# A change to a kernel

A Trainium2 kernel in Tile for eight cores. Each change is traced through the code before it is run; then its result is given, and at the end why.

## The inputs

From the reference program:

~~~python
kernel_name = 'mk_adj_resnorm_d2_adj_r2_5b0937'
~~~

The reference program's inputs, by name, type and shape, before any split over the cores:

~~~text
x: bfloat16 [16, 512, 128]
adj: bfloat16 [512, 512]
L0_gnn_W1: bfloat16 [256, 128]
L0_gnn_b1: bfloat16 [256]
L0_gnn_g1: bfloat16 [256]
L0_gnn_be1: bfloat16 [256]
L0_gnn_W2: bfloat16 [128, 256]
L0_gnn_b2: bfloat16 [128]
L0_gnn_g2: bfloat16 [128]
L0_gnn_be2: bfloat16 [128]
L1_gnn_alpha_train: bfloat16 [512]
L1_gnn_w: bfloat16 [128, 128]
L1_gnn_d: bfloat16 [128]
L1_gnn_fc_in_w: bfloat16 [128, 128]
L1_gnn_fc_in_b: bfloat16 [128]
~~~

## The kernel

This version passes the check below.

~~~python
import concourse.bass as bass
import concourse.tile as tile
from concourse import mybir
from math import comb
BF = mybir.dt.bfloat16
F32 = mybir.dt.float32
ALU = mybir.AluOpType
ACT = mybir.ActivationFunctionType
AX = mybir.AxisListType
EPS = 1e-5
DT = 0.125
SH = 0.125
GROUPS = [list(range(8))]
def input_shard_spec():
    return {"x": (("core_a", "core_b", "hbm"), None, None)}
def kernel(tc, ins, outs):
    nc = tc.nc
    out = outs[0]
    V, S, P, T = nc.vector, nc.scalar, nc.gpsimd, nc.tensor
    with tc.sbuf_pool(name="c", bufs=1) as sb, tc.psum_pool(name="pm", bufs=8) as pm:
        def st(shape, dt, name):
            return sb.tile(shape, dt, name=name)
        def bank(nm, dt=F32):
            return pm.tile([128, 512 if dt == F32 else 1024], dt, name=nm, tag="bank")
        wn = st([128, 128], BF, "wn")
        vec = st([8, 128], BF, "vec")
        al = st([128, 4], BF, "al")
        A = st([128, 4, 512], BF, "A")
        X = st([128, 2, 512], BF, "X")
        w1n = st([128, 2, 128], BF, "w1n")
        w2n = st([128, 256], BF, "w2n")
        fcw = st([128, 128], BF, "fcw")
        ident = st([128, 128], BF, "ident")
        ident2 = st([128, 128], BF, "ident2")
        dI = st([128, 128], BF, "dI")
        ones = st([128, 128], BF, "ones")
        mones = st([128, 1], BF, "mones")
        Cb = st([128, 128], BF, "Cb")
        ex1 = st([128, 2, 3], F32, "ex1")
        ex2 = st([128, 3], F32, "ex2")
        ev1 = st([128, 8, 6], F32, "ev1")
        ev2 = st([128, 8, 3], F32, "ev2")
        GX2 = st([128, 8, 4, 64], BF, "GX2")
        GX3 = st([128, 8, 4, 64], BF, "GX3")
        G3 = st([128, 4, 512], BF, "G3")
        every = [st([128, 8, 512], BF, f"every{b}") for b in range(2)]
        pid = nc.tensor.partition_id()
        coefs = sorted({comb(k, j) for k in range(8) for j in range(k + 1)})
        sid = {c: st([128, 128], BF, f"sid{c}") for c in coefs + [9]}
        fcs = {c: st([128, 128], BF, f"fcs{c}") for c in sorted({comb(8, j) for j in range(9)})}
        with tc.collective(replica_groups=GROUPS, shared_outs=[ev1[:], ev2[:], GX2[:], GX3[:], every[0][:], every[1][:]], sems=6) as cc, \
                tc.manual_schedule():
            S.preload_act_table_set("natural_log_exp_and_others")
            adj = ins["adj"].rearrange("(p k) m -> p k m", k=4)
            nc.sync.dma_start(A[:, 0:2, :], adj[:, 0:2, :])
            nc.scalar.dma_start(A[:, 2:4, :], adj[:, 2:4, :])
            nc.sync.dma_start(X[:], ins["x"].rearrange("b (p k) d -> p b (k d)", k=4))
            nc.sync.dma_start(w1n[:], ins["L0_gnn_W1"].rearrange("(c p) d -> p c d", c=2))
            nc.sync.dma_start(al[:], ins["L1_gnn_alpha_train"].rearrange("(p k) -> p k", k=4))
            nc.sync.dma_start(wn[:], ins["L1_gnn_w"][:, :])
            nc.sync.dma_start(vec[4:5, :], ins["L1_gnn_d"][:].unsqueeze(0))
            nc.sync.dma_start(vec[0:2, :], ins["L0_gnn_g1"].rearrange("(c p) -> c p", c=2))
            nc.sync.dma_start(vec[2:4, :], ins["L0_gnn_be1"].rearrange("(c p) -> c p", c=2))
            nc.sync.dma_start(vec[5:6, :], ins["L1_gnn_fc_in_b"][:].unsqueeze(0))
            nc.sync.dma_start(vec[6:7, :], ins["L0_gnn_g2"][:].unsqueeze(0))
            nc.sync.dma_start(vec[7:8, :], ins["L0_gnn_be2"][:].unsqueeze(0))
            V.memset(ones[:], 1.0)
            V.memset(mones[:], -1.0)
            V.memset(ex1[:], 1.0)
            V.memset(ex2[:], 1.0)
            eps = st([128, 1], F32, "eps")
            V.memset(eps[:], EPS)
            shb = st([128, 1], F32, "shb")
            V.memset(shb[:], SH)
            P.affine_select(out=ident[:], in_=ones[:], compare_op=ALU.is_equal, fill=0.0, base=0,
                            pattern=[[-1, 128]], channel_multiplier=1)
            nc.gpsimd.dma_start(fcw[:], ins["L1_gnn_fc_in_w"][:, :])
            nc.gpsimd.dma_start(w2n[:], ins["L0_gnn_W2"][:, :])
            wide = ones[:].unsqueeze(1).to_broadcast([128, 4, 128])
            warm_bank = bank("warm0")
            def warm(n):
                for _ in range(n):
                    T.matmul(warm_bank[:], lhsT=ones[:], rhs=wide, start=True, stop=True)
            warm(5)
            A4 = A[:].rearrange("p k (q j) -> p k j q", j=4)
            rs = st([128, 4], F32, "rs")
            junkA = st([128, 512], BF, "junkA")
            Ad = st([128, 4, 128], BF, "Ad")
            dps = bank("dps")
            ats = [bank(f"at{j}", BF) for j in range(4)]
            V.tensor_scalar(Cb[:], ident[:], 1.0 / 128, None, ALU.subtract)
            V.tensor_scalar(dI[:], ident[:], DT, None, ALU.mult)
            V.tensor_scalar(ident2[:], ident[:], 2.0, None, ALU.mult)
            sl = list(sid)
            for c in sl[:10]:
                V.tensor_scalar(sid[c][:], Cb[:], DT * c, None, ALU.mult)
            for k in range(4):
                P.affine_select(out=Ad[:, k, :], in_=A4[:, k, k, :], compare_op=ALU.is_equal, fill=0.0, base=0,
                                pattern=[[-1, 128]], channel_multiplier=1)
                if k % 2 == 0:
                    S.activation(junkA[:], A[:, k, :], ACT.Copy, accum_out=rs[:, k:k + 1])
                else:
                    V.tensor_reduce(rs[:, k:k + 1], A[:, k, :], AX.X, ALU.add)
            first = [True]
            def colsum(k):
                for j in range(4):
                    T.matmul(dps[:, j:j + 1], lhsT=A4[:, k, j, :], rhs=ones[:, 0:1], start=first[0], stop=False,
                             skip_group_check=True)
                    first[0] = False
            def tposeA(j, k):
                T.transpose(ats[j][:, k * 128:(k + 1) * 128], A4[:, k, j, :], ident[:])
            for k in range(2):
                colsum(k)
                for j in range(4):
                    tposeA(j, k)
            for k in range(2, 4):
                colsum(k)
            for j in range(4):
                T.matmul(dps[:, j:j + 1], lhsT=Ad[:, j, :], rhs=mones[:], start=False, stop=True, skip_group_check=True)
            for j in range(4):
                for k in range(2, 4):
                    tposeA(j, k)
            deg = st([128, 4], F32, "deg")
            dinv = st([128, 4], F32, "dinv")
            V.scalar_tensor_tensor(deg[:], dps[:, 0:4], 1.0, rs[:], ALU.add, ALU.add)
            S.activation(deg[:], deg[:], ACT.Ln)
            S.activation(dinv[:], deg[:], ACT.Exp, scale=-0.5)
            AT = st([128, 4, 512], BF, "AT")
            S.copy(AT[:, 0, :], ats[0][:, 0:512])
            ab = st([128, 4], F32, "ab")
            S.activation(ab[:], al[:], ACT.Exp, scale=-1.0)
            S.copy(AT[:, 1, :], ats[1][:, 0:512])
            S.copy(AT[:, 2, :], ats[2][:, 0:512])
            Xs = st([128, 2, 4, 128], BF, "Xs")
            Xv = X[:].rearrange("p b (k d) -> p b k d", k=4)
            dR = st([128, 4, 128], BF, "dR")
            for k in range(4):
                V.tensor_scalar(Xs[:, 0, k, :], Xv[:, 0, k, :], dinv[:, k:k + 1], None, ALU.mult)
            V.tensor_copy(AT[:, 3, :], ats[3][:, 0:512])
            for k in range(4):
                V.tensor_scalar(dR[:, k, :], ident[:], dinv[:, k:k + 1], None, ALU.mult)
            V.tensor_scalar(ab[:], ab[:], 1.0, 2.0 / DT, ALU.add, ALU.mult)
            for k in range(4):
                V.tensor_scalar(Xs[:, 1, k, :], Xv[:, 1, k, :], dinv[:, k:k + 1], None, ALU.mult)
            V.reciprocal(ab[:], ab[:])
            G = st([128, 4, 512], BF, "G")
            G4 = G[:].rearrange("p k (q j) -> p k j q", j=4)
            for k in range(4):
                P.tensor_tensor(A4[:, k, k, :], A4[:, k, k, :], ident[:], ALU.subtract)
            for k in (3, 2):
                P.tensor_scalar(G[:, k, :], A[:, k, :], ab[:, k:k + 1], None, ALU.mult)
            drow = st([128, 512], F32, "drow")
            aggT = st([128, 2, 512], BF, "aggT")
            wT = st([128, 128], BF, "wT")
            w1T = st([128, 256], BF, "w1T")
            tp = bank("tp", BF)
            T.transpose(tp[:, 256:384], w1n[:, 0, :], ident[:])
            T.transpose(tp[:, 384:512], w1n[:, 1, :], ident[:])
            T.transpose(tp[:, 0:128], wn[:], ident[:])
            S.copy(w1T[:], tp[:, 256:512])
            agg = [bank("agg0")]
            def agg_id(b):
                for j in range(4):
                    T.matmul(agg[b][:, j * 128:(j + 1) * 128], lhsT=Xs[:, b, j, :], rhs=ident[:],
                             start=(j == 0), stop=False, skip_group_check=True)
            def agg_mm(b, j):
                T.matmul(agg[b][:], lhsT=Xs[:, b, j, :], rhs=AT[:, j, :], start=False, stop=(j == 3), skip_group_check=True)
            agg_id(0)
            for j in range(4):
                agg_mm(0, j)
            drp = bank("drp")
            T.matmul(drp[:], lhsT=ones[:], rhs=dR[:].rearrange("p k q -> p (k q)"), start=True, stop=True)
            S.copy(drow[:], drp[:])
            for k in (0, 1):
                S.activation(G[:, k, :], A[:, k, :], ACT.Copy, scale=ab[:, k:k + 1])
            V.tensor_tensor(aggT[:, 0, :], agg[0][:], drow[:], ALU.mult)
            agg.append(bank("agg1"))
            agg_id(1)
            for j in range(4):
                agg_mm(1, j)
            h1 = {}
            bs = st([128, 2, 2, 6], F32, "bs")
            def do_w1(b):
                for c in range(2):
                    h1[c, b] = bank(f"h1{c}{b}")
                    T.matmul(h1[c, b][:], lhsT=w1T[:, c * 128:(c + 1) * 128], rhs=aggT[:, b, :], start=True, stop=True)
            do_w1(0)
            V.tensor_tensor(aggT[:, 1, :], agg[1][:], drow[:], ALU.mult)
            s512 = st([128, 2], F32, "s512")
            junk1 = st([128, 512], BF, "junk1")
            S.activation(junk1[:], h1[0, 0][:], ACT.Copy, accum_out=s512[:, 0:1])
            S.activation(junk1[:], h1[0, 0][:], ACT.Square, accum_out=s512[:, 1:2])
            V.bn_stats(bs[:, 1, 0, :], h1[1, 0][:])
            do_w1(1)
            tv = bank("tv", BF)
            T.transpose(tv[:, 0:8], vec[:], ident[0:8, 0:8])
            T.transpose(tv[:, 512:640], w2n[:, 0:128], ident[:])
            T.transpose(tv[:, 640:768], w2n[:, 128:256], ident[:])
            xtp = bank("xtp", BF)
            for b in range(2):
                for k in range(4):
                    T.transpose(xtp[:, b * 512 + k * 128:b * 512 + (k + 1) * 128], Xv[:, b, k, :], ident[:])
            V.bn_stats(bs[:, 0, 1, :], h1[0, 1][:])
            b3 = st([128, 9], F32, "b3")
            nm = st([128, 1], F32, "nm")
            V.memset(b3[:, 0:1], 512.0)
            V.tensor_scalar(b3[:, 1:2], s512[:, 0:1], 1.0 / 512, None, ALU.mult)
            V.tensor_scalar(nm[:], s512[:, 0:1], -1.0 / 512, None, ALU.mult)
            V.tensor_copy(b3[:, 3:9], bs[:, 0, 1, :])
            V.scalar_tensor_tensor(b3[:, 2:3], nm[:], s512[:, 0:1], s512[:, 1:2], ALU.mult, ALU.add)
            V.bn_stats(bs[:, 1, 1, :], h1[1, 1][:])
            V.bn_aggr(ex1[:, 0, 1:3], b3[:])
            V.bn_aggr(ex1[:, 1, 1:3], bs[:, 1].rearrange("p b s -> p (b s)"))
            inc1 = cc.remote_dma_broadcast_einops(ev1[:], ex1[:].rearrange("p c s -> p (c s)"),
                                                  remote_sem=cc.sems[0], repeat="R p f -> S p R f")
            cc.wait_inc(cc.sems[0], inc1, acquire=[ev1[:]])
            vc = st([128, 8], F32, "vc")
            V.tensor_copy(vc[:], tv[:, 0:8])
            V.tensor_copy(wT[:], tp[:, 0:128])
            dc = st([128, 1], F32, "dc")
            V.tensor_scalar(dc[:], vc[:, 4:5], 0.0, 1.0, ALU.max, ALU.min)
            wTd = st([128, 128], BF, "wTd")
            V.tensor_scalar(wTd[:], wT[:], dc[:], None, ALU.mult)
            xT = st([128, 2, 512], BF, "xT")
            S.copy(xT[:].rearrange("p b n -> p (b n)"), xtp[:])
            w2T = st([128, 256], BF, "w2T")
            S.copy(w2T[:], tv[:, 512:768])
            GT = st([128, 4, 512], BF, "GT")
            gs = st([128, 2, 4, 64], BF, "gs")
            wp = bank("wp")
            T.matmul(wp[:, 0:128], lhsT=wT[:], rhs=wTd[:], start=True, stop=True)
            gts = [bank(f"gt{h}", BF) for h in range(2)]
            for h in range(2):
                for jj in range(2):
                    for k in range(4):
                        o = jj * 512 + k * 128
                        T.transpose(gts[h][:, o:o + 128], G4[:, k, h * 2 + jj, :], ident[:])
            D = st([128, 128], BF, "D")
            V.scalar_tensor_tensor(D[:], wp[:, 0:128], DT, dI[:], ALU.mult, ALU.subtract)
            S.copy(GT[:, 0:2, :].rearrange("p j n -> p (j n)"), gts[0][:])
            V.tensor_copy(GT[:, 2:4, :].rearrange("p j n -> p (j n)"), gts[1][:])
            Pq = st([128, 10, 128], BF, "Pq")
            D2 = st([128, 128], BF, "D2")
            def Pk(k):
                return Pq[:, k if k < 4 else k + 1, :]
            P.tensor_copy(Pk(0), Cb[:])
            p1 = wp
            T.matmul(p1[:, 128:256], lhsT=ident[:], rhs=Cb[:], start=True, stop=False, skip_group_check=True)
            T.matmul(p1[:, 128:256], lhsT=D[:], rhs=Cb[:], start=False, stop=True, skip_group_check=True)
            T.matmul(p1[:, 256:384], lhsT=ident2[:], rhs=D[:], start=False, stop=False, skip_group_check=True)
            T.matmul(p1[:, 256:384], lhsT=D[:], rhs=D[:], start=False, stop=True, skip_group_check=True)
            def gpow(i):
                gp = bank(f"gp{i}")
                for j in range(4):
                    for k in range(4):
                        rhs = GT[:, k, bass.ds(pid * 64, 64)] if i == 0 else gs[:, 0, k, :]
                        T.matmul(gp[:, j * 64:(j + 1) * 64], lhsT=G4[:, k, j, :], rhs=rhs, start=(k == 0), stop=(k == 3))
                return gp
            gp0 = gpow(0)
            S.copy(Pk(1), p1[:, 128:256])
            S.copy(D2[:], p1[:, 256:384])
            mv1 = st([128, 2, 2], F32, "mv1")
            s1 = st([128, 2], F32, "s1")
            t1 = st([128, 2], F32, "t1")
            for c in range(2):
                V.bn_aggr(mv1[:, c, :], ev1[:, :, 3 * c:3 * c + 3])
            S.activation(s1[:], mv1[:, :, 1], ACT.Ln, bias=eps[:])
            S.activation(s1[:], s1[:], ACT.Exp, scale=-0.5)
            S.copy(gs[:, 0, :, :].rearrange("p j c -> p (j c)"), gp0[:, 0:256])
            V.tensor_tensor(s1[:], s1[:], vc[:, 0:2], ALU.mult)
            V.scalar_tensor_tensor(t1[:, 1:2], mv1[:, 1, 0:1], s1[:, 1:2], vc[:, 3:4], ALU.mult, ALU.subtract)
            V.scalar_tensor_tensor(t1[:, 0:1], mv1[:, 0, 0:1], s1[:, 0:1], vc[:, 2:3], ALU.mult, ALU.subtract, reverse1=True)
            hT = st([128, 2, 2, 512], BF, "hT")
            o2 = {}
            bs2 = st([128, 2, 6], F32, "bs2")
            def relu(b):
                V.tensor_scalar(hT[:, 1, b, :], h1[1, b][:], s1[:, 1:2], t1[:, 1:2], ALU.mult, ALU.max)
                S.activation(hT[:, 0, b, :], h1[0, b][:], ACT.Relu, bias=t1[:, 0:1], scale=s1[:, 0:1])
            def do_w2(b):
                o2[b] = bank(f"o2{b}")
                for c in (0, 1):
                    T.matmul(o2[b][:], lhsT=w2T[:, c * 128:(c + 1) * 128], rhs=hT[:, c, b, :], start=(c == 0), stop=(c == 1))
            p2 = bank("p2")
            T.matmul(p2[:, 0:256], lhsT=ident[:], rhs=Pq[:, 0:2, :], start=True, stop=False, skip_group_check=True)
            T.matmul(p2[:, 0:256], lhsT=D2[:], rhs=Pq[:, 0:2, :], start=False, stop=True, skip_group_check=True)
            T.matmul(p2[:, 256:384], lhsT=ident2[:], rhs=D2[:], start=False, stop=False, skip_group_check=True)
            T.matmul(p2[:, 256:384], lhsT=D2[:], rhs=D2[:], start=False, stop=True, skip_group_check=True)
            gp1 = gpow(1)
            relu(0)
            do_w2(0)
            relu(1)
            S.copy(Pq[:, 2:5, :].rearrange("p k e -> p (k e)"), p2[:, 0:384])
            S.copy(gs[:, 1, :, :].rearrange("p j c -> p (j c)"), gp1[:, 0:256])
            do_w2(1)
            p3 = bank("p3")
            p3o = p3[:].rearrange("p (k e) -> p k e", k=4)
            T.matmul(p3o, lhsT=ident[:], rhs=Pq[:, 0:4, :], start=True, stop=False)
            T.matmul(p3o, lhsT=Pq[:, 4, :], rhs=Pq[:, 0:4, :], start=False, stop=True)
            V.bn_stats(bs2[:, 0, :], o2[0][:])
            S.copy(Pq[:, 5:9, :].rearrange("p k e -> p (k e)"), p3[:])
            V.bn_stats(bs2[:, 1, :], o2[1][:])
            V.bn_aggr(ex2[:, 1:3], bs2[:].rearrange("p b s -> p (b s)"))
            inc2 = cc.remote_dma_broadcast_einops(ev2[:], ex2[:], remote_sem=cc.sems[1], repeat="R p f -> S p R f")
            cc.wait_inc(cc.sems[1], inc2, acquire=[ev2[:]])
            incg2 = cc.remote_dma_broadcast_einops(GX2[:].rearrange("p r j c -> p r (j c)"), gs[:, 0].rearrange("p j c -> p (j c)"),
                                                   remote_sem=cc.sems[2], repeat="R p f -> S p R f")
            cc.wait_inc(cc.sems[2], incg2, acquire=[GX2[:]])
            incg3 = cc.remote_dma_broadcast_einops(GX3[:].rearrange("p r j c -> p r (j c)"), gs[:, 1].rearrange("p j c -> p (j c)"),
                                                   remote_sem=cc.sems[3], repeat="R p f -> S p R f")
            cc.wait_inc(cc.sems[3], incg3, acquire=[GX3[:]])
            fm = st([128, 1], F32, "fm")
            fb = st([128, 1], F32, "fb")
            V.tensor_reduce(fm[:], fcw[:], AX.X, ALU.add)
            V.tensor_scalar(fb[:], vc[:, 5:6], 1.0 / SH, None, ALU.mult)
            V.tensor_tensor(fm[:], fb[:], fm[:], ALU.subtract)
            V.tensor_scalar(fm[:], fm[:], 1.0 / 128, None, ALU.mult)
            for c in fcs:
                V.tensor_scalar(fcs[c][:], fcw[:], fm[:], float(c), ALU.add, ALU.mult)
            for c in sl[10:]:
                V.tensor_scalar(sid[c][:], Cb[:], DT * c, None, ALU.mult)
            p4 = bank("p4")
            T.matmul(p4[:, 0:128], lhsT=ident[:], rhs=Pk(4), start=True, stop=False)
            T.matmul(p4[:, 0:128], lhsT=Pq[:, 4, :], rhs=Pk(4), start=False, stop=True)
            S.copy(Pk(8), p4[:, 0:128])
            z = {}
            for b in range(2):
                for h in range(2):
                    z[b, h] = bank(f"z{b}{h}")
            for b in range(2):
                for k in range(4):
                    T.matmul(z[b, k // 2][:, (k % 2) * 128:(k % 2 + 1) * 128], lhsT=xT[:, b, k * 128:(k + 1) * 128], rhs=Cb[:],
                             start=(k % 2 == 0), stop=False, skip_group_check=True)
            M = st([128, 9, 128], BF, "M")
            def do_M(i, eng):
                mp = bank(f"mp{i}")
                for jj in range(3):
                    j = 3 * i + jj
                    o = mp[:, jj * 128:(jj + 1) * 128]
                    T.matmul(o, lhsT=fcs[comb(8, j)][:], rhs=Pk(8 - j), start=(jj == 0), stop=(j == 8), skip_group_check=True)
                    for q in range(0, 8 - j):
                        cq = comb(q + j, j)
                        if j == 0 and q == 0:
                            cq = 9
                        T.matmul(o, lhsT=sid[cq][:], rhs=Pk(q), start=False, stop=(q == 7 - j), skip_group_check=True)
                (V.tensor_copy if eng is V else S.copy)(M[:, 3 * i:3 * i + 3, :].rearrange("p j e -> p (j e)"), mp[:, 0:384])
            do_M(2, S)
            do_M(1, S)
            mv2 = st([128, 2], F32, "mv2")
            s2 = st([128, 1], F32, "s2")
            t2 = st([128, 1], F32, "t2")
            V.bn_aggr(mv2[:], ev2[:])
            S.activation(s2[:], mv2[:, 1:2], ACT.Ln, bias=eps[:])
            S.activation(s2[:], s2[:], ACT.Exp, scale=-0.5)
            V.tensor_tensor(s2[:], s2[:], vc[:, 6:7], ALU.mult)
            V.scalar_tensor_tensor(t2[:], mv2[:, 0:1], s2[:], vc[:, 7:8], ALU.mult, ALU.subtract, reverse1=True)
            oT = st([128, 2, 512], BF, "oT")
            V.tensor_scalar(oT[:, 0, :], o2[0][:], s2[:], t2[:], ALU.mult, ALU.add)
            S.activation(oT[:, 1, :], o2[1][:], ACT.Identity, bias=t2[:], scale=s2[:])
            def do_z(b):
                for k in range(4):
                    T.matmul(z[b, k // 2][:, (k % 2) * 128:(k % 2 + 1) * 128], lhsT=oT[:, b, k * 128:(k + 1) * 128], rhs=Cb[:],
                             start=False, stop=True, skip_group_check=True)
            def layernorm(zd, za, dst, shift, nm):
                nd, na = len(zd), len(za)
                ss = st([128, nd + na], F32, f"ss{nm}")
                b6 = st([128, nd, 6], F32, f"b6{nm}")
                mvd = st([128, nd, 2], F32, f"mv{nm}")
                ja = st([128, 128], BF, f"ja{nm}")
                for g in range(max(nd, na)):
                    if g < nd:
                        V.bn_stats(b6[:, g, :], zd[g])
                    if g < na:
                        S.activation(ja[:], za[g], ACT.Square, accum_out=ss[:, nd + g:nd + g + 1])
                for g in range(nd):
                    V.bn_aggr(mvd[:, g, :], b6[:, g, :])
                S.activation(ss[:, nd:nd + na], ss[:, nd:nd + na], ACT.Ln, bias=eps[:], scale=1.0 / 128)
                S.activation(ss[:, 0:nd], mvd[:, :, 1], ACT.Ln, bias=eps[:])
                S.activation(ss[:], ss[:], ACT.Exp, scale=-0.5)
                for g in range(max(nd, na)):
                    if g < nd:
                        if shift:
                            V.tensor_scalar(dst(g), zd[g], ss[:, g:g + 1], SH, ALU.mult, ALU.add)
                        else:
                            V.tensor_scalar(dst(g), zd[g], ss[:, g:g + 1], None, ALU.mult)
                    if g < na:
                        if shift:
                            S.activation(dst(nd + g), za[g], ACT.Identity, bias=shb[:], scale=ss[:, nd + g:nd + g + 1])
                        else:
                            S.activation(dst(nd + g), za[g], ACT.Copy, scale=ss[:, nd + g:nd + g + 1])
            def blk(t, i):
                return t[:, i * 128:(i + 1) * 128]
            y = st([128, 2, 4, 128], BF, "y")
            do_z(0)
            do_z(1)
            do_M(0, V)
            for b in range(2):
                layernorm([blk(z[b, 0], 0), blk(z[b, 0], 1)], [blk(z[b, 1], 0), blk(z[b, 1], 1)],
                          lambda g: y[:, b, g, :], True, f"a{b}")
            for j in range(4):
                P.tensor_copy(G3[:, j, :].rearrange("p (r c) -> p r c", r=8), GX3[:, :, j, :])
            U = st([128, 3, 2, 512], BF, "U")
            def do_u(i, b):
                up = bank(f"u{i}{b}")
                for j in range(4):
                    rhs = GT[:, j, :] if i == 1 else GX2[:, :, j, :]
                    T.matmul(up[:], lhsT=y[:, b, j, :], rhs=rhs, start=(j == 0), stop=(j == 3))
                if i == 1:
                    V.tensor_copy(U[:, i, b, :], up[:])
                else:
                    S.copy(U[:, i, b, :], up[:])
            def do_yT(b):
                yp = bank(f"yp{b}", BF)
                for k in range(4):
                    T.transpose(yp[:, k * 128:(k + 1) * 128], y[:, b, k, :], ident[:])
                V.tensor_copy(U[:, 0, b, :], yp[:, 0:512])
            Zp = {}
            Zs = {}
            def reg(stage, b, k):
                t = Zp[stage, b, k // 2]
                return blk(t, k % 2)
            def do_m(stage, b, ks=range(4)):
                for h in range(2):
                    if 2 * h in ks:
                        Zp[stage, b, h] = bank(f"Z{stage}{b}{h}")
                for k in ks:
                    for i in range(3):
                        T.matmul(reg(stage, b, k), lhsT=U[:, i, b, k * 128:(k + 1) * 128], rhs=M[:, 3 * stage + i, :],
                                 start=(k % 2 == 0 and i == 0), stop=(stage == 2 and i == 2), skip_group_check=True)
            def do_app(stage, b, ks=range(4)):
                for k in ks:
                    for j in range(4):
                        T.matmul(reg(stage, b, k), lhsT=G3[:, j, k * 128:(k + 1) * 128], rhs=Zs[stage + 1, b][:, j, :], start=False, stop=(j == 3),
                                 skip_group_check=True)
            def evac(stage, b):
                zs = Zs[stage, b] = st([128, 4, 128], BF, f"Zs{stage}{b}")
                V.tensor_copy(zs[:, 0:2, :].rearrange("p k e -> p (k e)"), Zp[stage, b, 0][:, 0:256])
                S.copy(zs[:, 2:4, :].rearrange("p k e -> p (k e)"), Zp[stage, b, 1][:, 0:256])
            o_sb = [st([128, 4, 128], BF, f"o_sb{b}") for b in range(2)]
            ov = out.rearrange("(r b) (p k) d -> p r b (k d)", b=2, k=4)
            def finish(b):
                layernorm([reg(0, b, 0), reg(0, b, 1)], [reg(0, b, 2), reg(0, b, 3)], lambda g: o_sb[b][:, g, :], False, f"b{b}")
                inc = cc.remote_dma_broadcast_einops(every[b][:], o_sb[b][:].rearrange("p k d -> p (k d)"),
                                                     remote_sem=cc.sems[4 + b], repeat="R p f -> S p R f")
                cc.wait_inc(cc.sems[4 + b], inc, acquire=[every[b][:]])
            def store(b):
                nc.sync.dma_start(ov[:, 0:4, b, :], every[b][:, 0:4, :])
                nc.sync.dma_start(ov[:, 4:8, b, :], every[b][:, 4:8, :])
            do_u(1, 0)
            do_yT(0)
            do_u(2, 0)
            do_u(1, 1)
            do_m(2, 0)
            evac(2, 0)
            do_yT(1)
            do_u(2, 1)
            do_m(1, 0)
            do_app(1, 0)
            evac(1, 0)
            do_m(2, 1)
            evac(2, 1)
            do_m(0, 0)
            do_app(0, 0)
            finish(0)
            do_m(1, 1)
            do_app(1, 1)
            evac(1, 1)
            do_m(0, 1)
            do_app(0, 1)
            finish(1)
            store(0)
            store(1)
~~~

## The check

Each version is built for the chip and then run in the instruction-level simulator with its race detector on. The run must end, and the outputs must be finite and agree with the reference within bounds. A version can fail by a data race, a semaphore race, a deadlock, NaN or inf, wrong values, a read of memory that it has not written, or a refusal by the build. The simulator fills memory that was never written with NaN and refuses most reads of bytes that still belong to an earlier tile. Tile gives a tile its slot at its first write; tiles of one tag take their slots in the order in which the code first writes them, while other ready work may be reordered; a deadlock over slots is found when the kernel is built. The race detector takes semaphore waits and drains, with what follows from them, as order. Queue order serves between TensorE's matmuls and transposes, except in the row-tile case below; on another engine it does not order a compute instruction's write after an earlier compute instruction's read, whatever the distance. It also counts as data races, when nothing orders them, two engines on one PSUM bank and 32-partition quadrant, reads included; two matmuls from different row tiles of one tiling mode into one bank and quadrant; and two Pool instructions in which different Q7 cores both read or both write the same 16 partitions, the cores being counted from each operand's start partition. A wait on an engine's compute instruction covers its earlier compute instructions. Most reads of SBUF or PSUM bytes last written under another tensor's name are refused, padding included.

## Change 1, to the kernel above

~~~diff
--- before.py
+++ after.py
@@ -1,6 +1,8 @@
 import concourse.bass as bass
 import concourse.tile as tile
 from concourse import mybir
+from concourse.kernels.custom_comms.operand import DstId, get_peer_info, remote_transfer
+from concourse.libnrt import ArmIdentity
 from math import comb
 BF = mybir.dt.bfloat16
 F32 = mybir.dt.float32
@@ -11,6 +13,7 @@
 DT = 0.125
 SH = 0.125
 GROUPS = [list(range(8))]
+BY_LOGICAL = {ArmIdentity(k, n=128).logical: ArmIdentity(k, n=128).pa for k in range(128)}
 def input_shard_spec():
     return {"x": (("core_a", "core_b", "hbm"), None, None)}
 def kernel(tc, ins, outs):
@@ -48,7 +51,7 @@
         coefs = sorted({comb(k, j) for k in range(8) for j in range(k + 1)})
         sid = {c: st([128, 128], BF, f"sid{c}") for c in coefs + [9]}
         fcs = {c: st([128, 128], BF, f"fcs{c}") for c in sorted({comb(8, j) for j in range(9)})}
-        with tc.collective(replica_groups=GROUPS, shared_outs=[ev1[:], ev2[:], GX2[:], GX3[:], every[0][:], every[1][:]], sems=6) as cc, \
+        with tc.collective(replica_groups=GROUPS, shared_outs=[ev1[:], ev2[:], GX2[:], GX3[:], every[0][:], every[1][:]], sems=7) as cc, \
                 tc.manual_schedule():
             S.preload_act_table_set("natural_log_exp_and_others")
             adj = ins["adj"].rearrange("(p k) m -> p k m", k=4)
@@ -77,11 +80,11 @@
             nc.gpsimd.dma_start(fcw[:], ins["L1_gnn_fc_in_w"][:, :])
             nc.gpsimd.dma_start(w2n[:], ins["L0_gnn_W2"][:, :])
             wide = ones[:].unsqueeze(1).to_broadcast([128, 4, 128])
-            warm_bank = bank("warm0")
-            def warm(n):
+            def warm(n, nm):
+                wb = bank(nm)
                 for _ in range(n):
-                    T.matmul(warm_bank[:], lhsT=ones[:], rhs=wide, start=True, stop=True)
-            warm(5)
+                    T.matmul(wb[:], lhsT=ones[:], rhs=wide, start=True, stop=True)
+            warm(5, "w0")
             A4 = A[:].rearrange("p k (q j) -> p k j q", j=4)
             rs = st([128, 4], F32, "rs")
             junkA = st([128, 512], BF, "junkA")
@@ -126,23 +129,23 @@
             S.activation(deg[:], deg[:], ACT.Ln)
             S.activation(dinv[:], deg[:], ACT.Exp, scale=-0.5)
             AT = st([128, 4, 512], BF, "AT")
-            S.copy(AT[:, 0, :], ats[0][:, 0:512])
+            for j in range(3):
+                S.copy(AT[:, j, :], ats[j][:, 0:512])
             ab = st([128, 4], F32, "ab")
             S.activation(ab[:], al[:], ACT.Exp, scale=-1.0)
-            S.copy(AT[:, 1, :], ats[1][:, 0:512])
-            S.copy(AT[:, 2, :], ats[2][:, 0:512])
             Xs = st([128, 2, 4, 128], BF, "Xs")
             Xv = X[:].rearrange("p b (k d) -> p b k d", k=4)
             dR = st([128, 4, 128], BF, "dR")
             for k in range(4):
                 V.tensor_scalar(Xs[:, 0, k, :], Xv[:, 0, k, :], dinv[:, k:k + 1], None, ALU.mult)
-            V.tensor_copy(AT[:, 3, :], ats[3][:, 0:512])
             for k in range(4):
                 V.tensor_scalar(dR[:, k, :], ident[:], dinv[:, k:k + 1], None, ALU.mult)
+            V.tensor_copy(AT[:, 3, :], ats[3][:, 0:512])
             V.tensor_scalar(ab[:], ab[:], 1.0, 2.0 / DT, ALU.add, ALU.mult)
-            for k in range(4):
+            V.tensor_scalar(Xs[:, 1, 0, :], Xv[:, 1, 0, :], dinv[:, 0:1], None, ALU.mult)
+            V.reciprocal(ab[:], ab[:])
+            for k in range(1, 4):
                 V.tensor_scalar(Xs[:, 1, k, :], Xv[:, 1, k, :], dinv[:, k:k + 1], None, ALU.mult)
-            V.reciprocal(ab[:], ab[:])
             G = st([128, 4, 512], BF, "G")
             G4 = G[:].rearrange("p k (q j) -> p k j q", j=4)
             for k in range(4):
@@ -157,7 +160,6 @@
             T.transpose(tp[:, 256:384], w1n[:, 0, :], ident[:])
             T.transpose(tp[:, 384:512], w1n[:, 1, :], ident[:])
             T.transpose(tp[:, 0:128], wn[:], ident[:])
-            S.copy(w1T[:], tp[:, 256:512])
             agg = [bank("agg0")]
             def agg_id(b):
                 for j in range(4):
@@ -166,11 +168,14 @@
             def agg_mm(b, j):
                 T.matmul(agg[b][:], lhsT=Xs[:, b, j, :], rhs=AT[:, j, :], start=False, stop=(j == 3), skip_group_check=True)
             agg_id(0)
-            for j in range(4):
+            for j in range(2):
                 agg_mm(0, j)
             drp = bank("drp")
             T.matmul(drp[:], lhsT=ones[:], rhs=dR[:].rearrange("p k q -> p (k q)"), start=True, stop=True)
+            for j in range(2, 4):
+                agg_mm(0, j)
             S.copy(drow[:], drp[:])
+            S.copy(w1T[:], tp[:, 256:512])
             for k in (0, 1):
                 S.activation(G[:, k, :], A[:, k, :], ACT.Copy, scale=ab[:, k:k + 1])
             V.tensor_tensor(aggT[:, 0, :], agg[0][:], drow[:], ALU.mult)
@@ -227,14 +232,14 @@
             S.copy(w2T[:], tv[:, 512:768])
             GT = st([128, 4, 512], BF, "GT")
             gs = st([128, 2, 4, 64], BF, "gs")
-            wp = bank("wp")
-            T.matmul(wp[:, 0:128], lhsT=wT[:], rhs=wTd[:], start=True, stop=True)
             gts = [bank(f"gt{h}", BF) for h in range(2)]
             for h in range(2):
                 for jj in range(2):
                     for k in range(4):
                         o = jj * 512 + k * 128
                         T.transpose(gts[h][:, o:o + 128], G4[:, k, h * 2 + jj, :], ident[:])
+            wp = bank("wp")
+            T.matmul(wp[:, 0:128], lhsT=wT[:], rhs=wTd[:], start=True, stop=True)
             D = st([128, 128], BF, "D")
             V.scalar_tensor_tensor(D[:], wp[:, 0:128], DT, dI[:], ALU.mult, ALU.subtract)
             S.copy(GT[:, 0:2, :].rearrange("p j n -> p (j n)"), gts[0][:])
@@ -318,6 +323,7 @@
                 V.tensor_scalar(fcs[c][:], fcw[:], fm[:], float(c), ALU.add, ALU.mult)
             for c in sl[10:]:
                 V.tensor_scalar(sid[c][:], Cb[:], DT * c, None, ALU.mult)
+            warm(3, "w1")
             p4 = bank("p4")
             T.matmul(p4[:, 0:128], lhsT=ident[:], rhs=Pk(4), start=True, stop=False)
             T.matmul(p4[:, 0:128], lhsT=Pq[:, 4, :], rhs=Pk(4), start=False, stop=True)
@@ -342,9 +348,14 @@
                         if j == 0 and q == 0:
                             cq = 9
                         T.matmul(o, lhsT=sid[cq][:], rhs=Pk(q), start=False, stop=(q == 7 - j), skip_group_check=True)
+                if eng is None:
+                    return mp
                 (V.tensor_copy if eng is V else S.copy)(M[:, 3 * i:3 * i + 3, :].rearrange("p j e -> p (j e)"), mp[:, 0:384])
+            def evac_M(i, mp):
+                V.tensor_copy(M[:, 3 * i:3 * i + 3, :].rearrange("p j e -> p (j e)"), mp[:, 0:384])
             do_M(2, S)
-            do_M(1, S)
+            mp1 = do_M(1, None)
+            warm(4, "w2")
             mv2 = st([128, 2], F32, "mv2")
             s2 = st([128, 1], F32, "s2")
             t2 = st([128, 1], F32, "t2")
@@ -392,10 +403,11 @@
             y = st([128, 2, 4, 128], BF, "y")
             do_z(0)
             do_z(1)
-            do_M(0, V)
+            mp0 = do_M(0, None)
             for b in range(2):
                 layernorm([blk(z[b, 0], 0), blk(z[b, 0], 1)], [blk(z[b, 1], 0), blk(z[b, 1], 1)],
                           lambda g: y[:, b, g, :], True, f"a{b}")
+            evac_M(1, mp1)
             for j in range(4):
                 P.tensor_copy(G3[:, j, :].rearrange("p (r c) -> p r c", r=8), GX3[:, :, j, :])
             U = st([128, 3, 2, 512], BF, "U")
@@ -416,16 +428,17 @@
             Zp = {}
             Zs = {}
             def reg(stage, b, k):
-                t = Zp[stage, b, k // 2]
-                return blk(t, k % 2)
+                if (stage, b) == (0, 1):
+                    return blk(Zp[stage, b, k], 0)
+                return blk(Zp[stage, b, k // 2], k % 2)
             def do_m(stage, b, ks=range(4)):
-                for h in range(2):
-                    if 2 * h in ks:
-                        Zp[stage, b, h] = bank(f"Z{stage}{b}{h}")
+                own = (stage, b) == (0, 1)
                 for k in ks:
+                    if own or k % 2 == 0:
+                        Zp[stage, b, k if own else k // 2] = bank(f"Z{stage}{b}{k}")
                     for i in range(3):
                         T.matmul(reg(stage, b, k), lhsT=U[:, i, b, k * 128:(k + 1) * 128], rhs=M[:, 3 * stage + i, :],
-                                 start=(k % 2 == 0 and i == 0), stop=(stage == 2 and i == 2), skip_group_check=True)
+                                 start=((own or k % 2 == 0) and i == 0), stop=(stage == 2 and i == 2), skip_group_check=True)
             def do_app(stage, b, ks=range(4)):
                 for k in ks:
                     for j in range(4):
@@ -437,18 +450,28 @@
                 S.copy(zs[:, 2:4, :].rearrange("p k e -> p (k e)"), Zp[stage, b, 1][:, 0:256])
             o_sb = [st([128, 4, 128], BF, f"o_sb{b}") for b in range(2)]
             ov = out.rearrange("(r b) (p k) d -> p r b (k d)", b=2, k=4)
-            def finish(b):
-                layernorm([reg(0, b, 0), reg(0, b, 1)], [reg(0, b, 2), reg(0, b, 3)], lambda g: o_sb[b][:, g, :], False, f"b{b}")
-                inc = cc.remote_dma_broadcast_einops(every[b][:], o_sb[b][:].rearrange("p k d -> p (k d)"),
-                                                     remote_sem=cc.sems[4 + b], repeat="R p f -> S p R f")
-                cc.wait_inc(cc.sems[4 + b], inc, acquire=[every[b][:]])
-            def store(b):
-                nc.sync.dma_start(ov[:, 0:4, b, :], every[b][:, 0:4, :])
-                nc.sync.dma_start(ov[:, 4:8, b, :], every[b][:, 4:8, :])
+            def gather(b, lo, hi, sem):
+                src = o_sb[b][:].rearrange("p k d -> p (k d)")[:, lo:hi]
+                for arm in tc.SwitchCoreId([mybir.EngineType.Pool, mybir.EngineType.SP], n=128):
+                    r = arm.logical % 8
+                    pa0 = BY_LOGICAL[arm.logical - r]
+                    if r:
+                        peer = get_peer_info(arm.pa, pa0)
+                        cc.remote_dma_fused([remote_transfer(
+                            dst_ids=[DstId(rid=pa0.rid, pnc=pa0.pnc)], dma_engine_mask=peer.peer_dma_mask,
+                            remote_sem=cc.sems[sem].sem, src=src, dst=every[b][:, r, lo:hi])])
+                    else:
+                        total = 0
+                        for q in range(1, 8):
+                            total += bin(get_peer_info(BY_LOGICAL[arm.logical + q], pa0).peer_dma_mask).count("1")
+                        cc.wait_inc(cc.sems[sem], total, acquire=[every[b][:, :, lo:hi]], expected_ns=1500)
+                        nc.sync.dma_start(ov[:, 0, b, lo:hi], src)
+                        nc.sync.dma_start(ov[:, 1:8, b, lo:hi], every[b][:, 1:8, lo:hi])
             do_u(1, 0)
             do_yT(0)
             do_u(2, 0)
             do_u(1, 1)
+            evac_M(0, mp0)
             do_m(2, 0)
             evac(2, 0)
             do_yT(1)
@@ -460,12 +483,14 @@
             evac(2, 1)
             do_m(0, 0)
             do_app(0, 0)
-            finish(0)
+            layernorm([reg(0, 0, 0), reg(0, 0, 1)], [reg(0, 0, 2), reg(0, 0, 3)], lambda g: o_sb[0][:, g, :], False, "b0")
             do_m(1, 1)
             do_app(1, 1)
             evac(1, 1)
-            do_m(0, 1)
-            do_app(0, 1)
-            finish(1)
-            store(0)
-            store(1)
+            gather(0, 0, 512, 4)
+            for h in range(2):
+                do_m(0, 1, (2 * h, 2 * h + 1))
+            for h in range(2):
+                do_app(0, 1, (2 * h, 2 * h + 1))
+                layernorm([reg(0, 1, 2 * h)], [reg(0, 1, 2 * h + 1)], lambda g: o_sb[1][:, 2 * h + g, :], False, f"b1{h}")
+                gather(1, 256 * h, 256 * h + 256, 5 + h)
~~~

### Trace

1. Hunks in order.
- Imports; `BY_LOGICAL`, a host-side table of 128 cores.
- `sems=6` becomes 7.
- `warm(n, nm)` takes its own bank: w0, later w1 and w2, all tag "bank".
- AT copies 0..2 become adjacent on ScalarE. The AT[3] copy follows dR. `reciprocal(ab)` moves up. The w1T copy follows drow. drp moves between agg_mm 1 and 2.
- gt0 and gt1 come before wp.
- `do_M(…, None)` leaves mp1 and mp0 in PSUM; `evac_M` on VectorE empties them later.
- Z01 gets four banks, one per k.
- finish/store becomes `gather`: peers send to rank 0, which alone stores. It uses sems 4, 5, 6 and every[b].

2. Early reorder. Could a moved reader precede its writer? `ab` is written by the ScalarE Exp, then by VectorE's add/mult and `reciprocal`, still in that order; `P.tensor_scalar(G…, ab…)` and `S.activation(G…, scale=ab…)` come after in the text. drp reads dR, whose four writes now precede the AT[3] copy, so TensorE can run drp before agg_mm(0,3). w1T is written by `S.copy(w1T[:], tp[:, 256:512])` before `do_w1(0)` is traced. Every writer still precedes its reader.

3. Banks, first part, eight slots. w0, dps, at0..at3, tp, agg0 make 8. drp takes w0's slot, which only TensorE touched. agg1 can take dps, read once by `V.scalar_tensor_tensor(deg…)`. The four h1 tiles take the at slots, freed by the four AT copies. For tv and xtp, live are tp, h1×4; agg0 ends at the aggT[0] multiply and drp at `S.copy(drow…)`. That gives 5+2 = 7. tp stays live until VectorE's wT copy, which comes after the vc copy that reads tv, so tv must not need tp's slot; agg0's and drp's slots suffice. No cycle is found here.

4. gts before wp. Live: h1×4, tv, xtp and, until released, tp. gt0 gets agg1's slot, gt1 tp's after `V.tensor_copy(wT…)`, and wp that of xtp or tv after `S.copy(xT…)` / `S.copy(w2T…)`. Does any release depend on wp? The vc and wT copies come before D on VectorE, and xT and w2T before the GT[:, 0:2, :] copy on ScalarE; none reads wp. TensorE's transposes need G, from Pool and ScalarE, not wp. gp0 then makes h1×4 + gt0 + gt1 + wp + gp0 = 8. It closes.

5. Middle banks. After p3: o20, o21 live. w1 and p4 come and go (`S.copy(Pk(8)…)` frees p4). z×4 makes 6, mp2 7, mp1 8. w2 needs a ninth unless mp2 is gone: `S.copy(M[6:9])` follows only mp2's matmuls and earlier ScalarE work, and none of that needs w2. So w2 waits for a copy, not for ever. mp0: oT's two readers free o20 and o21, and w2 has no reader; live are z×4, mp1, mp0 = 6. u10 and yp0 give 8; u20 needs a z slot, freed when the first layernorm finishes its `dst` writes. VectorE's order is layernorms, `evac_M(1, mp1)`, u10 copy, yp0 copy; nothing ahead waits for u20.

6. M before its readers. `do_m(2,0)` reads M[6:9], written on ScalarE. `do_m(1,0)` reads M[3:6], written by `evac_M(1, mp1)` earlier. `do_m(0,0)` reads M[0:3], written by `evac_M(0, mp0)` ahead of `do_m(2,0)`. In mp0 the start sits on jj=0 only; the other columns find clear bits and overwrite, as the Trainium skill's PSUM page describes. `stop` alters nothing there.

7. Z01 keys. For k=0..3, `own` gives Zp[0,1,k] and start at i==0. `reg` returns columns 0:128 of that bank. do_m runs (0,1) then (2,3); all four banks exist before do_app(0,1,(0,1)). For other stages k=0 and k=2 write keys 0 and 1, as `evac` reads them. Z00 ×2, Z11 ×2, Z01 ×4 = 8 at most. Layernorm of half h: VectorE reads bank 2h, ScalarE bank 2h+1, and TensorE may be in the other two for h=1. Does any pair of engines meet in one bank? With a bank per k, none does.

8. Layernorm with nd=na=1: ss is [128,2], mvd [128,1,2]; dst(0)=k 2h, dst(1)=k 2h+1. Names end in b10 and b11, distinct from b0, a0, a1. gather's columns 256h:256h+256 are exactly k=2h and 2h+1.

9. gather, sender r=1: Pool sends o_sb[b][:, lo:hi] to `every[b][:, 1, lo:hi]` on the group's first core, incrementing cc.sems[sem]. r=4 and r=7 use their own rows. Three calls have sems 4, 5, 6, within sems=7, so no two phases share one. Root's total sums the popcounts of `get_peer_info(BY_LOGICAL[logical+q], pa0).peer_dma_mask` for q=1..7, the same function and pair that each sender uses. One increment per mask bit is what the code assumes; the helper's body is not printed.

10. Root's reads: row 0 comes from `src` itself, rows 1..7 from `every[b][:, 1:8, lo:hi]` after `wait_inc` with `acquire` over that range. Row 0 of every is never written, nor read. Shapes: ov[:, 1:8, b, lo:hi] is [128,7,256 or 512], matching. every stays in shared_outs. Could root's SP block the senders? Sends are on the peers' Pool queues and do not wait on root's stores, so there is no loop.

11. Ranks other than 0 no longer write `out`. Would that leave an unwritten output? Which cores' outputs the check reads is not shown, so no fault can be derived. That logical % 8 equals the broadcast rank is likewise implied, not printed.

12. Weighing: slots, M order and bank pairs close. The riskiest new access is root's SP read of `every[b][:, 1:8, lo:hi]`, closed by `cc.wait_inc(cc.sems[sem], total, acquire=…)`. What remains is unseen helper behaviour and outputs on the other cores; a pass is the likelier result.

Verdict before the run: it passes the check (chance of passing: 70 in 100).

### Result

The version passed the check.

## Why change 1 passed

A near version read memory that it had not written, or went out of bounds:

~~~text
concourse.bass_interp.WorkerFailure: Worker process crashed during simulation: 3 (exit code 1), 4 (exit code 1), 5 (exit code 1), 6 (exit code 1), 7 (exit code 1), 8 (exit code 1)
Worker 3 raised RuntimeError: Attempt to read data for sbuf tensor every0_121 (id: 27) accessed memory that's uninitialized
(The other workers' errors are in this exception's `raised`, and on stderr.)
~~~

From that version to this one:

~~~diff
--- before.py
+++ after.py
@@ -453,5 +453,5 @@
             def gather(b, lo, hi, sem):
                 src = o_sb[b][:].rearrange("p k d -> p (k d)")[:, lo:hi]
-                for arm in tc.SwitchCoreId([mybir.EngineType.Pool], n=128):
+                for arm in tc.SwitchCoreId([mybir.EngineType.Pool, mybir.EngineType.SP], n=128):
                     r = arm.logical % 8
                     pa0 = BY_LOGICAL[arm.logical - r]
@@ -466,6 +466,6 @@
                             total += bin(get_peer_info(BY_LOGICAL[arm.logical + q], pa0).peer_dma_mask).count("1")
                         cc.wait_inc(cc.sems[sem], total, acquire=[every[b][:, :, lo:hi]], expected_ns=1500)
-                nc.sync.dma_start(ov[:, 0, b, lo:hi], src)
-                nc.sync.dma_start(ov[:, 1:8, b, lo:hi], every[b][:, 1:8, lo:hi])
+                        nc.sync.dma_start(ov[:, 0, b, lo:hi], src)
+                        nc.sync.dma_start(ov[:, 1:8, b, lo:hi], every[b][:, 1:8, lo:hi])
             do_u(1, 0)
             do_yT(0)
~~~

The new gather is a push to the group's first core only. In the `if r:` arms a peer sends `src` to `every[b][:, r, lo:hi]` on core `pa0`; nothing is written into the peer's own `every[b]`. The place most easily broken is therefore the read of `every[b]` by the stores.

In the near version both `nc.sync.dma_start` lines stood after the switch, so all eight cores ran them. On ranks other than 0, `every[b][:, 1:8, lo:hi]` has no writer. Worker 3's message says so: a read of `every0_121` that is "uninitialized". `every0` is the b=0 buffer; the only line that reads it is the `1:8` store of `gather(0, 0, 512, 4)`.

The passing version indents both stores into the `else` arm and adds `mybir.EngineType.SP` to the switch, since the arm now holds sync-queue work. There `cc.wait_inc(cc.sems[sem], total, acquire=[every[b][:, :, lo:hi]], expected_ns=1500)` announces the count. It executes nothing itself, but the root's later read of the acquired buffer waits for that arm's `total`, by which time rows 1 to 7 have landed. Row 0 comes from `src`. The deciding rule, that unwritten memory may as a rule not be read, comes from the checker and its message.

On a chip. No chip run of this version is shown, and a pass in the simulator leaves that open.

The trace in hindsight. Steps 9 and 10 decided it: peers write only rows 1 to 7 on the first core, and only that core reads them, after the acquire.

Step 6 holds: `do_M` gives `start=(jj == 0)` for every `i`, so what it says of mp0 is true of mp1 and mp2 as well. Step 3's "8" for w0, dps, at0..at3, tp, agg0 recounts to 8, and step 5's peak to z×4, mp1, mp0, u10, yp0 = 8.



Step 9 took one increment per mask bit as an assumption about an unprinted helper, and step 11 left open which outputs are compared; the pass shows that the simulator accepts that count and the outputs left unwritten on the other ranks.

To carry over. When a broadcast to all cores becomes a push to one, check that every read of the destination buffer sits in the arm of the core that receives it, after the acquire that covers those bytes.
